# A change to a kernel

A Trainium2 kernel in raw Bass. Each change is traced through the code before it is run; then its result is given, and at the end why.

## The inputs

From the reference program:

~~~python
kernel_name = 'mk_gnn_resnorm_d2_gnn_r8_0d7f06'
~~~

The reference program's inputs, by name, type and shape:

~~~text
x: float32 [12500, 128]
src: int32 [212500]
dst: int32 [212500]
edge_attr_128: float32 [212500, 128]
L0_gnn_WQ: float32 [128, 128]
L0_gnn_WK: float32 [128, 128]
L0_gnn_WV: float32 [128, 128]
L0_gnn_WE: float32 [128, 128]
L0_gnn_bn_gamma: float32 [128]
L0_gnn_bn_beta: float32 [128]
L1_gnn_W: float32 [128, 128]
L1_gnn_att_src: float32 [128]
L1_gnn_att_dst: float32 [128]
L1_gnn_bias_gat: float32 [128]
L1_gnn_W1: float32 [128, 128]
L1_gnn_b1: float32 [128]
L1_gnn_g1: float32 [128]
L1_gnn_be1: float32 [128]
L1_gnn_W2: float32 [128, 128]
L1_gnn_b2: float32 [128]
L1_gnn_g2: float32 [128]
L1_gnn_be2: float32 [128]
~~~

## The kernel

This version passes the check below. Parts that the changes do not touch are left out, as marked.

~~~python
from contextlib import ExitStack
import concourse.bass as bass
from concourse import mybir
F32 = mybir.dt.float32
I32 = mybir.dt.int32
ALU = mybir.AluOpType
ACT = mybir.ActivationFunctionType
AX = mybir.AxisListType.X
P = 128
D = 128
H = 8
DH = D // H
N = 12500
E = 212500
G = 512
NG = -(-N // G)
NP = NG * G
T = G // P
NB = NP // P
CE = 512
K = CE // P
U, V = 8, 16
B = 8
STAGES = 3
NC = -(-(-(-E // CE)) // V) * V
CR = 104
CJ = NC // CR
W = 64
# ... lines 29 to 39 left out
LEAD = 2
# ... lines 41 to 50 left out
    def __init__(self, eng, sem, start=0):
        self.eng, self.sem, self.start, self.n = eng, sem, start, 0
# ... lines 53 to 56 left out
def alone(eng, passed):
    eng.sem_inc(passed, 1)
def lead(eng, sems, by):
    for sem in sems:
        eng.sem_inc(sem, by)
# ... lines 62 to 75 left out
def exists(g):
    return not isinstance(g, int) or g < NG
# ... lines 78 to 98 left out
def window_base(nc, eng, m, c, j):
    base = eng.value_load(m["base_row"][0:1, bass.ds(c, 1)], min_val=0, max_val=N - 1)
    return nc.s_assert_within(base + j * W, 0, N - 1, skip_runtime_bounds_check_because="j*64 is at most the chunk's "
                              "largest destination less base[c]")
# ... lines 103 to 117 left out
def build(nc, xt, xk, src_cols, dst_rows, dst_cols, edges, weights, vectors, out):
    with ExitStack() as ctx:
        def sb(name, shape, dt=F32):
            return ctx.enter_context(nc.sbuf_tensor(name, shape, dt))
# ... lines 122 to 141 left out
        m["ident"] = sb("ident", [P, P])
# ... lines 143 to 145 left out
        m["passed"] = ctx.enter_context(nc.semaphore("passed"))
# ... lines 147 to 162 left out
def edges0(nc, m, xk, src_cols, dst_rows, dst_cols, edges, weights, vectors):
    with ExitStack() as ctx:
        sem = lambda name: counted(nc, ctx, m, name)
        sb = lambda name, shape, dt=F32: ctx.enter_context(nc.sbuf_tensor(name, shape, dt))
        ps = lambda name, shape: ctx.enter_context(nc.psum_tensor(name, shape, F32))
# ... lines 168 to 170 left out
        base_ready, base_stored, base_back = sem("base_ready"), sem("base_stored"), sem("base_back")
        ident_zero, made, step, scratch_free = sem("ident_zero"), sem("made"), sem("pro_step"), sem("scratch_free")
        projected, taken = sem("projected"), sem("taken")
        kv_stored = [sem(f"kv_stored{s}") for s in range(STAGES)]
        q_stored = [sem(f"q_stored{s}") for s in range(2)]
        rows = acc[0:CR, 0, 0:CJ * CE].rearrange("p (j e) -> p j e", e=CE)
        low = acc[0:CR, 0, CJ * CE:2 * CJ * CE].rearrange("p (j e) -> p j e", e=CE)
        rows_i = acc[0:CR, 0, 2 * CJ * CE:3 * CJ * CE].bitcast(I32).rearrange("p (j e) -> p j e", e=CE)
        cols_i = acc[:, 0, 3 * CJ * CE:3 * CJ * CE + NC * K].bitcast(I32).rearrange("p (c k) -> p c k", k=K)
        nodes_x = acc[:, 1, :].rearrange("p (g k q) -> p g k q", k=T, q=P)
        base_f = sb("base_f", [P, CJ])
        base_i = sb("base_i", [P, CJ], I32)
        far_f = sb("far_f", [P, CJ])
        far_i = sb("far_i", [P, CJ], I32)
        base_all_i = sb("base_all_i", [P, NC], I32)
        base_all = sb("base_all", [P, NC])
        far_row = sb("far_row", [P, NC + 1])
        kv_out = sb("kv_out", [P, STAGES, T, 2 * D])
        q_out = sb("q_out", [P, 2, T, D])
        kv_rows = m["kv_table"].rearrange("(g p k) d -> g p (k d)", k=T, p=P)
        q_rows = m["q_table"].rearrange("(g p k) d -> g p (k d)", k=T, p=P)
        src_in = [sem(f"src_in{i}") for i in range(2)]
        edge_in = [sem(f"edge_in{u}") for u in range(4)]
        window_in = [sem(f"window_in{u}") for u in range(4)]
        kv_in = m["rows_in"][0:U]
# ... lines 196 to 203 stand in the diff
        eat = sb("eat", [P, 4, CE])
        qw = sb("qw", [W, 4, D])
        local = sb("local", [W, 4, CE])
        line = sb("line", [P, 1])
        kv = sb("kv_g", [P, U, K, ROW0])
        hot = sb("hot", [P, 4, K, W])
        hott = sb("hott", [W, 2, CE])
        prod = sb("prod", [P, CE])
        score = sb("score", [P, 2, K * H])
        sums = sb("sums", [W, 2, D + H])
        ps_pair = ps("ps_pair", [P, 2, 2, CE])
        ps_eh = ps_pair[:, 0].rearrange("p b (k d) -> p b k d", d=D)
        ps_q = ps_pair[:, 1].rearrange("p b (k d) -> p b k d", d=D)
        ps_sum = ps("ps_sum", [P, 2, CE // 2])
        ps_turn = ps("ps_turn", [P, 2, CE])
        ps_iota = ps("ps_iota", [P, CE])[:, 0:W]
        regs = ctx.enter_context(ExitStack())
        block = ctx.enter_context(nc.Block())
        @block.sync
        def _(sp):
            sp.dma_start(rows_i, dst_rows.rearrange("(p j) e -> p j e", j=CJ)).then_inc(rows_in, 16)
            sp.dma_start(cols_i, dst_cols).then_inc(cols_in, 16)
            def load_src(first, i):
                sp.dma_start(idx[:, i], src_cols[:, bass.ds(first, B * K)]).then_inc(src_in[i], 16)
# ... lines 228 to 241 left out
                sp.wait_ge(taken, 2 * g + 2)
                sp.dma_start(kv_rows[g], kv_out[:, g % STAGES].rearrange("p k d -> p (k d)")).then_inc(kv_stored[g % STAGES], 16)
            sp.wait_ge(local_ready, 1)
            sp.dma_start(m["local_table"].rearrange("(p j) e -> p j e", j=CJ), low).then_inc(local_stored, 16)
            for g in range(6):
                store_kv(g)
            sp.wait_ge(base_stored, 32)
            sp.dma_start(m["base_row"][0:1, 0:NC], m["base_table"].unsqueeze(0)).then_inc(base_back, 16)
            sp.dma_start(m["base_row"][FAR_ROW:FAR_ROW + 1, 0:NC], m["far_table"].unsqueeze(0)).then_inc(base_back, 16)
            sp.dma_start(base_all_i[:], m["base_table"].partition_broadcast(P)).then_inc(base_back, 16)
            for g in range(6, NG):
                store_kv(g)
            sp.wait_ge(local_stored, 16)
            for u in range(4):
                load_local(u, u)
                load_edges(u, u)
            for g in range(NG):
                sp.wait_ge(taken, 2 * NG + g + 1)
                sp.dma_start(q_rows[g], q_out[:, g % 2].rearrange("p k d -> p (k d)")).then_inc(q_stored[g % 2], 16)
            sp.wait_ge(base_back, 48)
            for s in range(2):
                sp.wait_ge(q_stored[s], 16 * ((NG + 1 - s) // 2))
            load_bases(sp, m, bases[0:4], 0)
            for u in range(4):
                load_window(u, u)
# ... lines 267 to 273 stand in the diff
                    load_window(v, v)
                if v % B == 5 and not (peeled and c + 11 >= NC):
                    sp.wait_ge(kv_in[7], landed(c, v % U, 16 * K, U))
                    load_src((c - v) * K + (v // B + 2) * (B * K), v // B)
            over_chunks(sp, body, NC, V)
        @block.gpsimd
        def _(pool):
            nc.gpsimd.memset(m["ident"][:], 0.0).then_inc(ident_zero, 1)
            pool.wait_ge(ident_zero, 1)
            nc.gpsimd.affine_select(out=m["ident"][:], in_=m["ident"][:], compare_op=ALU.not_equal, fill=1.0,
                                    base=0, pattern=[[-1, P]], channel_multiplier=1).then_inc(made, 1)
            nc.gpsimd.iota(m["iota"][:], pattern=[[1, W]], base=0, channel_multiplier=0,
                           allow_small_or_imprecise_dtypes=True).then_inc(made, 1)
            nc.gpsimd.iota(m["shifts"][:], pattern=[[W, SHIFTS]], base=0, channel_multiplier=0,
                           allow_small_or_imprecise_dtypes=True).then_inc(made, 1)
            nc.gpsimd.memset(m["power"][:], -0.5).then_inc(made, 1)
            nc.gpsimd.iota(line[:], pattern=[[0, 1]], base=0, channel_multiplier=1,
                           allow_small_or_imprecise_dtypes=True).then_inc(made, 1)
            pool.wait_ge(scratch_free, 1)
            pool.wait_ge(local_stored, 16)
            nc.gpsimd.memset(acc[:, 0], 0.0).then_inc(clear, 1)
            def gather(c, v, last=False):
                u, i = v % U, v // B
                if u == 0:
                    pool.wait_ge(src_in[i], landed(c, v, 16, V))
                alone(pool, m["passed"])
                for k in range(-(-LAST // P) if last else K):
                    nc.gpsimd.indirect_dma_start(
                        out=kv[:, u, k, 0:2 * D], out_offset=None, in_=m["kv_table"],
                        in_offset=bass.IndirectOffsetOnAxis(ap=idx[:, i, u * K + k:u * K + k + 1],
                                                            axis=0)).then_inc(kv_in[u], 16)
            for s in range(STAGES):
                pool.wait_ge(kv_stored[s], 16 * (-(-(NG - s) // STAGES)))
            for u in range(U):
                gather(u, u)
            def body(c, v, peeled):
                pool.wait_ge(summed, c + 1 + LEAD)
                gather(c + U, (v + U) % V, peeled and c + U == NC - 1)
            over_chunks(pool, body, NC - U, V)
            pool.wait_ge(made, 5)
# ... lines 314 to 320 stand in the diff
                for piece, (first, end) in enumerate(XK_PIECES):
                    if g == first:
                        pe.wait_ge(xk_in[piece], 16)
                if g >= 2:
                    pe.wait_ge(taken, 2 * g - 2)
                for k in range(T):
                    mm = nc.tensor.matmul(ps_pair[:, g % 2, k // 2, at(k % 2, 2 * D)], nodes_x[:, g, k], wkv, start=True, stop=True)
                    if k % 2 == 1:
                        mm.then_inc(projected, 1)
            for g in range(NG):
                pe.wait_ge(taken, 2 * NG - 2 + g // 2 * 2 if g < 4 else 2 * NG + g - 3)
                for k in range(T):
                    mm = nc.tensor.matmul(ps_pair[:, 1 - g % 4 // 2, g % 2, at(k, D)], nodes_x[:, g, k], m["w"][:, WQ], start=True, stop=True)
                mm.then_inc(projected, 1)
            pe.wait_ge(made, 5)
            pe.wait_ge(taken, 3 * NG)
            def spread_out(c, u, first=False):
                b = u % 2
                pe.wait_ge(edge_in[u % 4], landed(c, u % 4, 16, 4))
                if not first:
                    pe.wait_ge(gated, c - 1 + LEAD)
                for k in range(K):
                    nc.tensor.matmul(ps_eh[:, b, k], eat[:, u % 4, at(k, P)], m["w"][:, WE], start=True, stop=True)
                pe.wait_ge(window_in[u % 4], landed(c, u % 4, 16, 4))
# ... lines 345 to 351 stand in the diff
                pe.wait_ge(valued, c + 1)
                pe.wait_ge(sums_out, c - 1 + LEAD)
                for k in range(K):
                    mm = nc.tensor.matmul(ps_sum[0:W, b, 0:D + H], hot[:, u % 4, k], kv[:, u, k, D:ROW0],
                                          start=(k == 0), stop=(k == K - 1))
                mm.then_inc(summed, 1)
            def turn_sums(c, u):
# ... lines 359 to 365 stand in the diff
            spread_out(0, 0, True)
            spread_out(1, 1, True)
            def body(c, u, peeled):
                sum_up(c, u)
                if not (peeled and c + 2 >= NC):
                    spread_out(c + 2, (u + 2) % U)
                turn_sums(c, u)
            over_chunks(pe, body, NC, U)
        @block.scalar
        def _(act):
            act.dma_start(m["w"][:], weights).then_inc(weights_in, 16)
            for piece, (first, end) in enumerate(XK_PIECES):
                act.dma_start(acc[:, 1, first * G:end * G], xk[:, first * G:end * G]).then_inc(xk_in[piece], 16)
            act.dma_start(m["vec"][:], vectors).then_inc(weights_in, 16)
            lead(act, [sums_out], LEAD)
            for g in range(NG):
                if g >= STAGES:
                    act.wait_ge(kv_stored[g % STAGES], 16 * (g // STAGES))
                for half in range(2):
                    act.wait_ge(projected, 2 * g + half + 1)
                    nc.scalar.activation(kv_out[:, g % STAGES, 2 * half:2 * half + 2].rearrange("p k d -> p (k d)"),
                                         ps_pair[:, g % 2, half], ACT.Identity).then_inc(taken, 1)
            for g in range(NG):
                if g >= 2:
                    act.wait_ge(q_stored[g % 2], 16 * (g // 2))
# ... lines 391 to 393 left out
            def keep_sums(c, u):
                b = u % 2
                act.wait_ge(summed, c + 1 + LEAD)
                act.wait_ge(turned, c - 1 + LEAD)
                nc.scalar.copy(sums[:, b], ps_sum[0:W, b, 0:D + H]).then_inc(sums_out, 1)
            def weigh(c, u):
                act.wait_ge(scored, c + 1)
# ... lines 401 to 409 left out
        def _(dve):
# ... lines 411 to 421 left out
            nc.vector.tensor_tensor(low, rows, base_f[0:CR, :].unsqueeze(2).to_broadcast([CR, CJ, CE]),
                                    ALU.subtract).then_inc(local_ready, 1)
            dve.wait_ge(cols_in, 16)
            do(nc.vector.tensor_copy(m["dst_local"][:], cols_i))
            dve.sem_inc(scratch_free, 1)
            dve.wait_ge(base_back, 48)
            do(nc.vector.tensor_copy(base_all[:], base_all_i[:]))
            do(nc.vector.tensor_tensor(m["dst_local"][:], m["dst_local"][:],
                                       base_all[:].unsqueeze(2).to_broadcast([P, NC, K]), ALU.subtract))
            reach = far_row[FAR_ROW:FAR_ROW + 1]
            do(nc.vector.tensor_copy(reach[:, 0:NC], m["base_row"][FAR_ROW:FAR_ROW + 1, 0:NC]))
            do(nc.vector.tensor_reduce(reach[:, NC:NC + 1], reach[:, 0:NC], AX, ALU.max))
            do(nc.vector.tensor_copy(m["base_row"][FAR_ROW:FAR_ROW + 1, NC:NC + 1], reach[:, NC:NC + 1]))
            dve.wait_ge(made, 5)
            do(nc.vector.memset(ps_turn[:, :, 0:2 * W], 0.0))
            do(nc.vector.tensor_copy(ps_iota, m["iota"][:]))
            lead(dve, [gated, added], LEAD)
            def one_hot(c, u):
                nc.vector.tensor_tensor(hot[:, u % 4],
                                        m["dst_local"][:, bass.ds(c, 1), :].rearrange("p a k -> p (a k)")
                                        .unsqueeze(2).to_broadcast([P, K, W]),
                                        ps_iota.unsqueeze(1).to_broadcast([P, K, W]),
                                        ALU.is_equal).then_inc(hot_ready, 1)
            def one_hot_turned(c, u):
                dve.wait_ge(local_in[u % 4], landed(c, u % 4, 16, 4))
                nc.vector.tensor_scalar(hott[:, u % 2], local[:, u % 4], line[0:W], None, ALU.is_equal).then_inc(hott_ready, 1)
            def attend(c, u):
# ... lines 449 to 455 stand in the diff
                dve.wait_ge(mult, c * 2 + 1)
                nc.vector.tensor_tensor(prod[:], prod[:], flat(ps_eh[:, b]), ALU.mult).then_inc(gated, 1)
                dve.wait_ge(gated, c + 1 + LEAD)
                nc.vector.tensor_reduce(score[:, b], prod[:].rearrange("p (h d) -> p h d", d=DH), AX,
                                        ALU.add).then_inc(mult, 1)
                dve.wait_ge(mult, c * 2 + 2)
                nc.vector.tensor_scalar(score[:, b], score[:, b], CLIP, -CLIP, ALU.min, ALU.max).then_inc(scored, 1)
            def value(c, u):
                dve.wait_ge(weighed, c + 1)
                values = kv[:, u, :, D:2 * D].rearrange("p k (h d) -> p k h d", d=DH)
                nc.vector.tensor_tensor(values, values, kv[:, u, :, 2 * D:ROW0].unsqueeze(3).to_broadcast([P, K, H, DH]),
                                        ALU.mult).then_inc(valued, 1)
            bases = base_registers(dve, regs, U, "dve0_base")
            def add_up(c, u):
                b = u % 2
                window = acc[:, 0:2, bass.ds(known_base(nc, dve, bases[u]), W)]
                dve.wait_ge(turned, c + 1 + LEAD)
                dve.wait_ge(added, c + LEAD)
                nc.vector.tensor_tensor(window, window, ps_turn[:, b, 0:2 * W].rearrange("p (a w) -> p a w", w=W),
                                        ALU.add).then_inc(added, 1)
            for c in range(3):
                one_hot(c, c)
            one_hot_turned(0, 0)
            one_hot_turned(1, 1)
# ... lines 480 to 497 left out
def far_windows0(nc, m, src_cols, edges):
    with ExitStack() as ctx:
        sem = lambda name: counted(nc, ctx, m, name)
        sb = lambda name, shape, dt=F32: ctx.enter_context(nc.sbuf_tensor(name, shape, dt))
        ps = lambda name, shape: ctx.enter_context(nc.psum_tensor(name, shape, F32))
        src_in, edge_in, kv_in = sem("far0_src_in"), sem("far0_edge_in"), sem("far0_kv_in")
        hot_ready, turned, copied = sem("far0_hot_ready"), sem("far0_turned"), sem("far0_copied")
        spread, scored, weighed = sem("far0_spread"), sem("far0_scored"), sem("far0_weighed")
        valued, summed, added, step = sem("far0_valued"), sem("far0_summed"), sem("far0_added"), sem("far0_step")
# ... lines 507 to 527 left out
        def _(pool):
            def body(c, j, visit):
                pool.wait_ge(src_in, visit * 16)
                alone(pool, m["passed"])
# ... lines 532 to 537 left out
        def _(pe):
            def body(c, j, visit):
                pe.wait_ge(edge_in, visit * 32)
                pe.wait_ge(hot_ready, visit)
                alone(pe, m["passed"])
                for k in range(K):
                    mm = nc.tensor.transpose(ps_hott[0:W, at(k, P)], hot[:, k], m["ident"][:])
                mm.then_inc(turned, 1)
                pe.wait_ge(copied, visit)
                alone(pe, m["passed"])
                for k in range(K):
                    nc.tensor.matmul(ps_q[:, k], hott[:, at(k, P)], qw[:], start=True, stop=True)
                for k in range(K):
                    mm = nc.tensor.matmul(ps_eh[:, k], eat[:, at(k, P)], m["w"][:, WE], start=True, stop=True)
                mm.then_inc(spread, 1)
                pe.wait_ge(valued, visit)
                alone(pe, m["passed"])
                for k in range(K):
                    nc.tensor.matmul(ps_sum[:, 0:W], kv[:, k, D:2 * D], hot[:, k], start=(k == 0), stop=(k == K - 1))
                for k in range(K):
                    mm = nc.tensor.matmul(ps_sum[0:H, W:2 * W], pex[:, k], hot[:, k], start=(k == 0), stop=(k == K - 1))
                mm.then_inc(summed, 1)
            over_far_windows(pe, m, body)
        @block.scalar
        def _(act):
            def body(c, j, visit):
                act.wait_ge(turned, visit)
                nc.scalar.copy(hott[:], ps_hott[0:W, :]).then_inc(copied, 1)
                act.wait_ge(scored, visit)
# ... lines 567 to 569 left out
        def _(dve):
            dve.sem_inc(step, 4)
            def body(c, j, visit):
                do = Steps(dve, step, visit * 4).ordered
                do(nc.vector.tensor_tensor(nodes[:], m["iota"][:], m["shifts"][:, bass.ds(j, 1)].to_broadcast([P, W]),
                                           ALU.add))
                nc.vector.tensor_tensor(hot[:], m["dst_local"][:, bass.ds(c, 1), :].rearrange("p a k -> p (a k)")
                                        .unsqueeze(2).to_broadcast([P, K, W]),
                                        nodes[:].unsqueeze(1).to_broadcast([P, K, W]),
                                        ALU.is_equal).then_inc(hot_ready, 1)
                dve.wait_ge(spread, visit)
# ... lines 581 to 584 left out
                nc.vector.tensor_scalar(score[:], score[:], CLIP, -CLIP, ALU.min, ALU.max).then_inc(scored, 1)
                dve.wait_ge(weighed, visit)
                values = kv[:, :, D:2 * D].rearrange("p k (h d) -> p k h d", d=DH)
                nc.vector.tensor_tensor(values, values, pex[:].unsqueeze(3).to_broadcast([P, K, H, DH]),
# ... lines 589 to 591 left out
                dve.wait_ge(summed, visit)
# ... lines 593 to 596 left out
def batch_norm_scale(nc, do, mv, rstd, scale, shift, gamma, beta):
    do(nc.vector.tensor_tensor(scale, rstd, gamma, ALU.mult))
    do(nc.vector.tensor_tensor(shift, mv[:, 0:1], scale, ALU.mult))
    return nc.vector.tensor_tensor(shift, beta, shift, ALU.subtract)
# ... lines 601 to 611 left out
def nodes0(nc, m, xt):
    with ExitStack() as ctx:
        done_with, m["used"] = m["used"], []
        sem = lambda name: counted(nc, ctx, m, name)
        sb = lambda name, shape, dt=F32: ctx.enter_context(nc.sbuf_tensor(name, shape, dt))
        ps = lambda name, shape: ctx.enter_context(nc.psum_tensor(name, shape, F32))
# ... lines 618 to 629 left out
        rate, both = m["rate"], m["both"]
        inv = sb("inv", [P, NB * H])
        stats = sb("bn_slices", [P, NG, 6])
        mv, scale, shift = sb("bn_mv", [P, 2]), sb("bn_scale", [P, 1]), sb("bn_shift", [P, 1])
# ... lines 634 to 681 left out
        def _(pe):
            nc.tensor.matmul(ps_wide[:, 0, 0:D], w[:, W1G], m["ident"][:], start=True, stop=True).then_inc(wt_turned, 1)
            def turn_den(piece):
                first, end = DEN_PIECES[piece]
                for i in range((end - first) * T):
                    mm = nc.tensor.matmul(ps_rows[:, piece, at(i, H)], acc[0:H, 1, at(first * T + i, P)],
                                          m["ident"][0:H, 0:H], start=True, stop=True)
                mm.then_inc(den_turned, 1)
            def spread_inv(g):
# ... lines 691 to 693 left out
                for k in range(T):
                    mm = nc.tensor.matmul(ps_wide[:, g % 2, at(k, P)], y[:, g % 4, at(k, P)], m["ident"][:], start=True, stop=True)
                mm.then_inc(inv_spread, 1)
# ... lines 697 to 712 left out
            def variance(g):
# ... lines 714 to 716 left out
                for k in range(T):
                    mm = nc.tensor.matmul(ps_small[:, g % 2, k:k + 1], sq[:, g % 2, at(k, P)], over_d[:], start=True, stop=True)
                mm.then_inc(var_made, 1)
            def multiply(g):
# ... lines 721 to 723 left out
                for k in range(T):
                    mm = nc.tensor.matmul(ps_xl[:, g % 2 * T + k, 0:ROW1], third[:, at(g * T + k, P)], waug[:],
                                          start=True, stop=True)
                mm.then_inc(rows_made, 1)
            centre(0)
            nc.tensor.matmul(ps_small[:, 0, 0:1], centre_w[:], shift[:], start=True, stop=True).then_inc(ct_made, 1)
# ... lines 730 to 739 left out
        def _(act):
            act.wait_ge(wt_turned, 1)
            nc.scalar.copy(w1gt[:], ps_wide[:, 0, 0:D]).then_inc(wt_copied, 1)
            for g in range(NG):
# ... lines 744 to 748 left out
                nc.scalar.copy(y[:, g % 4].rearrange("p (b d) -> p b d", d=DH),
                               inv[:, at(g, T * H)].unsqueeze(2).to_broadcast([P, T * H, DH])).then_inc(inv_wide, 1)
# ... lines 751 to 758 left out
        def _(dve):
            do = Steps(dve, h_step).ordered
            nc.vector.memset(over_d[:], 1.0 / D).then_inc(prepared, 1)
            nc.vector.tensor_scalar(centre_w[:], m["ident"][:], 1.0 / D, None, ALU.subtract).then_inc(prepared, 1)
# ... lines 763 to 805 left out
            def scale_rows(g):
# ... lines 807 to 809 left out
                    dve.wait_ge(row_out[g % 4], 16 * (g // 4))
                    dve.wait_ge(aside, g - 3)
                nc.vector.tensor_tensor(xl[:, g % 4], ps_xl[:, at(g % 2, T), 0:ROW1],
                                        rate[:, at(g, T)].unsqueeze(2).to_broadcast([P, T, ROW1]), ALU.mult).then_inc(scaled, 1)
            do(nc.vector.tensor_tensor(shift[:], mv[:, 0:1], scale[:], ALU.mult))
            nc.vector.tensor_tensor(shift[:], vec[:, BETA0:BETA0 + 1], shift[:], ALU.subtract).then_inc(shift_ready, 1)
            add_x(0)
            dve.wait_ge(ct_made, 1)
            nc.vector.tensor_copy(ct[:], ps_small[:, 0, 0:1]).then_inc(ct_ready, 1)
            add_x(1)
            add_x(2)
            for g in range(NG):
                add_eps(g)
                if exists(g + 3):
                    add_x(g + 3)
                if g >= 1:
                    scale_rows(g - 1)
            scale_rows(NG - 1)
def edges1(nc, m, src_cols):
    with ExitStack() as ctx:
        sem = lambda name: ctx.enter_context(nc.semaphore(name))
        sb = lambda name, shape, dt=F32: ctx.enter_context(nc.sbuf_tensor(name, shape, dt))
        ps = lambda name, shape: ctx.enter_context(nc.psum_tensor(name, shape, F32))
        src_in = [sem(f"src1_in{i}") for i in range(2)]
        ad_in = [sem(f"ad_in{u}") for u in range(U)]
# ... lines 835 to 842 stand in the diff
        self_step, self_ready, self_spread, self_kept = sem("self_step"), sem("self_ready"), sem("self_spread"), sem("self_kept")
        rate_spread, x1_ready, row_turned, row_kept = sem("rate_spread"), sem("x1_ready"), sem("row_turned"), sem("row_kept")
        x1_stored = [sem(f"x1_stored{b}") for b in range(NG // 5)]
        ones_set = sem("ones_set1")
        idx = sb("idx1", [P, 2, B * K], I32)
        adw = sb("adw", [P, U, W])
        xg = sb("xg", [P, V, K, ROW1])
        ones = m["w"][:, WQ]
        raw, off, pw = m["raw"], m["off"], m["pw"]
        top = sb("top", [P, 2, W])
        col = sb("col", [W, 2])
        newm = sb("newm", [P, 2, W])
        drop = sb("drop", [P, 2, W])
        pws = sb("pws", [P, 2, W])
        ps_lg = ps("ps_lg", [P, 4, G])
        lg, fade = ps_lg[:, :, 0:K * W].rearrange("p b (k w) -> p b k w", w=W), ps_lg[:, :, K * W:(K + 1) * W]
        ps_tops = ps("ps_tops", [P, 2, G])
        ps_top, ps_max = ps_tops[:, :, 0:P], ps_tops[:, :, P:P + W]
        ps_sum = ps("ps_sum1", [P, 2, CE // 2])
        ps_iota = ps("ps_iota1", [P, G])[:, 0:W]
        regs = ctx.enter_context(ExitStack())
        block = ctx.enter_context(nc.Block())
        acc, third = m["acc"], m["third"]
        rate, both, self_logit = m["rate"], m["both"], m["self_logit"]
        x1t = acc[:, 1].rearrange("p (g n) -> p g n", n=G)
        ad = off.rearrange("p k w -> p (k w)")[0:NB, 0:P]
        @block.sync
        def _(sp):
# ... lines 871 to 889 left out
            def body(c, u, peeled):
                if u % U == 0 and not (peeled and c + U >= NC):
                    load_bases(sp, m, bases, c + U)
                sp.wait_ge(largest, c + 1)
# ... lines 894 to 902 left out
        def _(pool):
            def gather(c, u, last=False):
                if u % B == 0:
                    pool.wait_ge(src_in[u // B], landed(c, u, 16, V))
                alone(pool, m["passed"])
# ... lines 908 to 914 left out
            def body(c, u, peeled):
                pool.wait_ge(summed, c + 1 + LEAD)
# ... lines 917 to 919 left out
        def _(pe):
            lead(pe, [summed], LEAD)
            nc.tensor.matmul(ps_tops[0:NB, 0, 0:P], both[:, :, 1], m["ident"][:], start=True, stop=True).then_inc(ad_turned, 1)
            def spread_rate(g):
                if g >= 2:
                    pe.wait_ge(x1_ready, g - 1)
                for k in range(T):
                    mm = nc.tensor.matmul(ps_lg[:, g % 2, at(k, P)], rate[:, g * T + k:g * T + k + 1].to_broadcast([P, P]),
                                          m["ident"][:], start=True, stop=True)
                mm.then_inc(rate_spread, 1)
            def spread_self(g):
                pe.wait_ge(self_ready, 1)
                if g >= 2:
                    pe.wait_ge(self_kept, g - 1)
                for k in range(T):
                    mm = nc.tensor.matmul(ps_lg[:, 2 + g % 2, at(k, P)],
                                          self_logit[:, g * T + k:g * T + k + 1].to_broadcast([P, P]),
                                          m["ident"][:], start=True, stop=True)
                mm.then_inc(self_spread, 1)
            def turn_row(g):
                pe.wait_ge(x1_ready, g + 1)
                if g == 0:
                    pe.wait_ge(ad_copied, 1)
                if g >= 2:
                    pe.wait_ge(row_kept, g - 1)
                nc.tensor.matmul(ps_tops[:, g % 2], m["w"][:, W1G], x1t[:, g], start=True, stop=True).then_inc(row_turned, 1)
            spread_rate(0)
            for g in range(NG):
                spread_self(g)
                if exists(g + 1):
                    spread_rate(g + 1)
                turn_row(g)
# ... lines 952 to 963 stand in the diff
                for k in range(K):
                    nc.tensor.matmul(ps_sum[:, b, 0:W], xg[:, u, k, 0:D], pw[:, b, k], start=(k == 0), stop=(k == K - 1))
                nc.tensor.matmul(ps_sum[:, b, W:2 * W], ones, pws[:, b], start=True, stop=True).then_inc(summed, 1)
            for c in range(3):
                turn_top(c, c)
                spread_max(c, c)
            turn_top(3, 3)
            sum_up(0, 0)
            def body(c, u, peeled):
                if not (peeled and c + 3 >= NC):
                    spread_max(c + 3, (u + 3) % V)
                if not (peeled and c + 4 >= NC):
                    turn_top(c + 4, (u + 4) % V)
                if not (peeled and c + 1 >= NC):
                    sum_up(c + 1, (u + 1) % V)
            over_chunks(pe, body, NC, V)
        @block.scalar
        def _(act):
            lead(act, [weighed], LEAD)
            act.wait_ge(ad_turned, 1)
            nc.scalar.copy(ad, ps_tops[0:NB, 0, 0:P]).then_inc(ad_copied, 1)
            for g in range(NG):
                act.wait_ge(self_spread, g + 1)
                act.wait_ge(x1_ready, g + 1)
# ... lines 988 to 991 left out
            def weigh(c, u, j, first=False):
                b = u % 2
                base = known_base(nc, act, bases[j])
                act.wait_ge(shifted, c + 1)
                if not first:
                    act.wait_ge(summed, c - 1 + LEAD)
# ... lines 998 to 1000 left out
            def logits(c, u, first=False):
                if not first:
                    act.wait_ge(weighed, c - 3 + LEAD)
                act.wait_ge(ad_in[u % U], landed(c, u % U, 16, U))
                short = 16 * (K - -(-LAST // P)) if isinstance(c, int) and c == NC - 1 else 0
# ... lines 1006 to 1024 left out
        def _(dve):
# ... lines 1026 to 1047 left out
            dve.wait_ge(ad_stored, 16)
            def find_off(c, u):
                t = raw[:, u % 4]
                dve.wait_ge(summed_logit, c + 1)
                nc.vector.scalar_tensor_tensor(lg[:, u % 4], t, SLOPE, t, ALU.mult, ALU.max).then_inc(leaky, 1)
                nc.vector.tensor_tensor(off[:], m["dst_local"][:, bass.ds(c, 1), :].rearrange("p a k -> p (a k)")
                                        .unsqueeze(2).to_broadcast([P, K, W]),
                                        ps_iota.unsqueeze(1).to_broadcast([P, K, W]),
                                        ALU.not_equal).then_inc(off_ready, 1)
            def mask(c, u):
                t = lg[:, u % 4]
                dve.wait_ge(off_ready, c + 1)
                dve.wait_ge(leaky, c + 1)
                nc.vector.scalar_tensor_tensor(t, off[:], MASKED, t, ALU.mult, ALU.add).then_inc(masked, 1)
            def find_top(c, u):
                dve.wait_ge(masked, c + 1)
                nc.vector.tensor_reduce(top[:, u % 2], lg[:, u % 4].rearrange("p k w -> p w k"), AX,
                                        ALU.max).then_inc(largest, 1)
            def max_column(c, u):
                b = u % 2
                dve.wait_ge(turned, c + 1)
                nc.vector.tensor_reduce(col[:, b:b + 1], ps_top[0:W, b, 0:P], AX, ALU.max).then_inc(column, 1)
            bases = base_registers(dve, regs, U + 2, "dve1_base")
            def new_max(c, u, j, first=False):
                b = u % 2
# ... lines 1073 to 1079 stand in the diff
                b = u % 2
                dve.wait_ge(max_step, c + 1)
                nc.vector.tensor_tensor(drop[:, b], running, newm[:, b], ALU.subtract)
                nc.vector.tensor_tensor(lg[:, u % 4], lg[:, u % 4], newm[:, b].unsqueeze(1).to_broadcast([P, K, W]),
                                        ALU.subtract).then_inc(shifted, 1)
            def sum_slots(c, u):
                dve.wait_ge(weighed, c + 1 + LEAD)
                nc.vector.tensor_reduce(pws[:, u % 2], pw[:, u % 2].rearrange("p k w -> p w k"), AX,
                                        ALU.add).then_inc(slots_summed, 1)
            def rescale(c, u, j):
                window = acc[:, 0:2, bass.ds(known_base(nc, dve, bases[j]), W)]
                dve.wait_ge(weighed, c + 1 + LEAD)
                nc.vector.tensor_tensor(window, window, fade[:, u % 4].unsqueeze(1).to_broadcast([P, 2, W]),
                                        ALU.mult).then_inc(rescaled, 1)
                return window
            def add_up(c, u, window):
                dve.wait_ge(rescaled, c + 1)
                dve.wait_ge(summed, c + 1 + LEAD)
# ... lines 1098 to 1115 stand in the diff
                if u == 0:
                    load_bases(dve, m, bases[0:U] if peeled else bases, c)
                if not done(3):
                    max_column(c + 3, (u + 3) % U)
                if not done(4):
                    find_off(c + 4, (u + 4) % U)
                if not done(2):
                    running = new_max(c + 2, (u + 2) % U, u + 2)
                if not done(4):
                    mask(c + 4, (u + 4) % U)
                if not done(2):
                    shift(c + 2, (u + 2) % U, running)
                window = rescale(c, u, u)
                if not done(4):
                    find_top(c + 4, (u + 4) % U)
                add_up(c, u, window)
                if not done(1):
                    sum_slots(c + 1, (u + 1) % U)
                dve.wait_ge(added, c + 1)
            over_chunks(dve, body, NC, U)
def far_windows1(nc, m, src_cols):
    with ExitStack() as ctx:
        sem = lambda name: ctx.enter_context(nc.semaphore(name))
        sb = lambda name, shape, dt=F32: ctx.enter_context(nc.sbuf_tensor(name, shape, dt))
        ps = lambda name, shape: ctx.enter_context(nc.psum_tensor(name, shape, F32))
        ones_set = sem("far1_ones_set")
        src_in, ad_in, xl_in = sem("far1_src_in"), sem("far1_ad_in"), sem("far1_xl_in")
        summed_logit, largest, turned = sem("far1_summed_logit"), sem("far1_largest"), sem("far1_turned")
        column, spread, shifted = sem("far1_column"), sem("far1_spread"), sem("far1_shifted")
        weighed, summed, added, step = sem("far1_weighed"), sem("far1_summed"), sem("far1_added"), sem("far1_step")
# ... lines 1146 to 1152 left out
        col = sb("far1_col", [W, 1])
        ps_top, ps_max, ps_sum = ps("far1_ps_top", [P, G]), ps("far1_ps_max", [P, G]), ps("far1_ps_sum", [P, CE])
# ... lines 1155 to 1165 left out
        def _(pool):
            def body(c, j, visit):
                pool.wait_ge(src_in, visit * 16)
                alone(pool, m["passed"])
# ... lines 1170 to 1175 left out
        def _(pe):
            pe.wait_ge(ones_set, 1)
            def body(c, j, visit):
                pe.wait_ge(largest, visit)
                alone(pe, m["passed"])
                nc.tensor.transpose(ps_top[0:W, 0:P], top[:], m["ident"][:]).then_inc(turned, 1)
                pe.wait_ge(column, visit)
                nc.tensor.matmul(ps_max[:, 0:W], col[:].to_broadcast([W, P]), m["ident"][0:W, 0:W],
                                 start=True, stop=True).then_inc(spread, 1)
# ... lines 1185 to 1187 left out
                for k in range(K):
                    mm = nc.tensor.matmul(ps_sum[:, W:2 * W], ones[:], pw[:, k], start=(k == 0), stop=(k == K - 1))
                mm.then_inc(summed, 1)
            over_far_windows(pe, m, body)
        @block.scalar
        def _(act):
            def body(c, j, visit):
# ... lines 1195 to 1200 left out
                act.wait_ge(shifted, visit)
# ... lines 1202 to 1206 left out
        def _(dve):
            nc.vector.memset(ones[:], 1.0).then_inc(ones_set, 1)
            dve.sem_inc(step, 6)
            def body(c, j, visit):
                do = Steps(dve, step, visit * 6).ordered
                do(nc.vector.tensor_tensor(nodes[:], m["iota"][:], m["shifts"][:, bass.ds(j, 1)].to_broadcast([P, W]),
                                           ALU.add))
                do(nc.vector.tensor_tensor(off[:], m["dst_local"][:, bass.ds(c, 1), :].rearrange("p a k -> p (a k)")
                                           .unsqueeze(2).to_broadcast([P, K, W]),
                                           nodes[:].unsqueeze(1).to_broadcast([P, K, W]), ALU.not_equal))
# ... lines 1217 to 1219 left out
                nc.vector.tensor_reduce(top[:], lg[:].rearrange("p k w -> p w k"), AX, ALU.max).then_inc(largest, 1)
                dve.wait_ge(turned, visit)
                nc.vector.tensor_reduce(col[:], ps_top[0:W, 0:P], AX, ALU.max).then_inc(column, 1)
                base = window_base(nc, dve, m, c, j)
                running = third[:, bass.ds(base, W)]
                dve.wait_ge(spread, visit)
                do(nc.vector.tensor_tensor(newm[:], running, ps_max[:, 0:W], ALU.max))
                nc.vector.tensor_tensor(drop[:], running, newm[:], ALU.subtract)
                nc.vector.tensor_tensor(lg[:], lg[:], newm[:].unsqueeze(1).to_broadcast([P, K, W]),
                                        ALU.subtract).then_inc(shifted, 1)
                window = acc[:, 0:2, bass.ds(base, W)]
                dve.wait_ge(weighed, visit)
                do(nc.vector.tensor_tensor(window, window, fade[:].unsqueeze(1).to_broadcast([P, 2, W]), ALU.mult))
                dve.wait_ge(summed, visit)
# ... lines 1234 to 1237 left out
def nodes1(nc, m, out):
    with ExitStack() as ctx:
        sem = lambda name: ctx.enter_context(nc.semaphore(name))
        sb = lambda name, shape, dt=F32: ctx.enter_context(nc.sbuf_tensor(name, shape, dt))
        ps = lambda name, shape: ctx.enter_context(nc.psum_tensor(name, shape, F32))
# ... lines 1243 to 1264 left out
        scale, shift, dev = sb("scale1", [P, 2]), sb("shift1", [P, 2]), sb("dev1", [P, 2])
# ... lines 1266 to 1301 left out
        def _(pe):
# ... lines 1303 to 1317 left out
            for g in range(NG):
# ... lines 1319 to 1324 left out
                for k in range(T):
                    nc.tensor.matmul(ps_y[:, g % 4, k], third[:, at(g * T + k, P)], centre2[:], start=True, stop=False)
                    mm = nc.tensor.matmul(ps_y[:, g % 4, k], r[:, g % 4, at(k, P)], centre1[:], start=False, stop=True)
                mm.then_inc(y_turned, 1)
        @block.scalar
        def _(act):
            def hidden(g):
                if g >= 4:
                    act.wait_ge(lin2, g - 3)
                nc.scalar.activation(r[:, g % 4, 0:SG], acc[:, 0, at(g, SG)], ACT.Relu, bias=shift[:, 0:1],
# ... lines 1335 to 1347 left out
            def last_relu(g):
                if g >= 4:
                    act.wait_ge(y_turned, g - 3)
                nc.scalar.activation(r[:, g % 4], acc[:, 1, at(g, G)], ACT.Relu, bias=shift[:, 1:2],
# ... lines 1352 to 1365 left out
        def _(dve):
            dve.wait_ge(bias_made, 1)
            nc.vector.tensor_tensor(bias[:], ps_bias[:, 0:1], vec[:, B1:B1 + 1], ALU.add).then_inc(bias_ready, 1)
            nc.vector.tensor_scalar(centre1[:], m["ident"][:], 1.0 / D, None, ALU.subtract).then_inc(centres_made, 1)
            nc.vector.tensor_scalar(centre2[:], m["ident"][:], 1.0 / D, 2.0, ALU.subtract, ALU.mult).then_inc(centres_made, 1)
# ... lines 1371 to 1397 left out
            do(nc.vector.tensor_tensor(shift[:, 0:1], mean[:], scale[:, 0:1], ALU.mult))
            do(nc.vector.tensor_tensor(shift[:, 0:1], vec[:, BE1:BE1 + 1], shift[:, 0:1], ALU.subtract))
            nc.vector.scalar_tensor_tensor(shift[:, 0:1], bias[:], scale[:, 0:1], shift[:, 0:1], ALU.mult, ALU.add).then_inc(scaled, 1)
# ... lines 1401 to 1420 left out
            batch_norm_scale(nc, do, mv[:, 1], dev[:, 1:2], scale[:, 1:2], shift[:, 1:2], vec[:, G2:G2 + 1],
# ... lines 1422 to 1431 left out
            def normalise(g):
# ... lines 1433 to 1435 left out
                nc.vector.tensor_tensor(xo[:, g % 3], ps_y[:, g % 4], lrs[:, g % 2].unsqueeze(2).to_broadcast([P, T, D]),
# ... lines 1437 to 1470 left out
~~~

## The check

Each version is built for the chip and then run in the instruction-level simulator with its race detector on. The run must end, and the outputs must be finite and agree with the reference within bounds. A version can fail by a data race, a semaphore race, a deadlock, NaN or inf, wrong values, a read of memory that it has not written, or a refusal by the build. The simulator fills memory that was never written with NaN and refuses most reads of bytes that still belong to an earlier tile.

## Change 1, to the kernel above

~~~diff
--- before.py
+++ after.py
@@ -196,8 +196,8 @@
         local_in = [sem(f"local_in{u}") for u in range(4)]
         local_ready, local_stored, line_made = sem("local_ready"), sem("local_stored"), sem("line_made")
         hot_ready, hott_ready = sem("hot_ready"), sem("hott_ready")
-        sums_out, turned = sem("sums_out"), sem("sums_turned")
-        spread, gated, scored = sem("spread"), sem("gated"), sem("scored")
+        sums_out, turned = sem("sums_out"), sem("spread_and_turned")
+        gated, scored = sem("gated"), sem("scored")
         weighed, valued, summed, added = sem("weighed"), sem("valued"), sem("summed"), sem("added")
         mult, clear = sem("mult"), sem("cleared")
         idx = sb("idx", [P, 2, B * K], I32)
@@ -267,7 +267,7 @@
             def body(c, v, peeled):
                 if v == 0:
                     load_bases(sp, m, bases[0:V - 4] if peeled else bases, c + 4)
-                sp.wait_ge(spread, c + 1 + LEAD)
+                sp.wait_ge(turned, c + 1)
                 if not (peeled and c + 4 >= NC):
                     load_local(c + 4, v)
                     load_edges(c + 4, v)
@@ -314,7 +314,7 @@
             pool.wait_ge(clear, 1)
         @block.tensor
         def _(pe):
-            lead(pe, [spread, summed, turned], LEAD)
+            lead(pe, [summed], LEAD)
             wkv = m["w"][:, WK:WV + 1, :].rearrange("p a d -> p (a d)")
             pe.wait_ge(weights_in, 32)
             for g in range(NG):
@@ -345,7 +345,8 @@
                 pe.wait_ge(hott_ready, c + 1)
                 for k in range(K):
                     mm = nc.tensor.matmul(ps_q[:, b, k], hott[:, b, at(k, P)], qw[:, u % 4], start=True, stop=True)
-                mm.then_inc(spread, 1)
+                if first:
+                    mm.then_inc(turned, 1)
             def sum_up(c, u):
                 b = u % 2
                 pe.wait_ge(hot_ready, c + 1)
@@ -359,7 +360,6 @@
                 b = u % 2
                 pe.wait_ge(sums_out, c + 1 + LEAD)
                 pe.wait_ge(added, c - 1 + LEAD)
-                alone(pe, m["passed"])
                 nc.tensor.matmul(ps_turn[:, b, 0:W], sums[:, b, 0:D], m["ident"][0:W, 0:W], start=True, stop=True)
                 nc.tensor.matmul(ps_turn[0:H, b, W:2 * W], sums[:, b, D:D + H], m["ident"][0:W, 0:W],
                                  start=True, stop=True).then_inc(turned, 1)
@@ -449,7 +449,7 @@
                 b = u % 2
                 short = 16 * (K - -(-LAST // P)) if isinstance(c, int) and c == NC - 1 else 0
                 flat = lambda v: v.rearrange("p k d -> p (k d)")
-                dve.wait_ge(spread, c + 1 + LEAD)
+                dve.wait_ge(turned, c + 1)
                 dve.wait_ge(kv_in[u], landed(c, u, 16 * K, U) - short)
                 nc.vector.tensor_tensor(prod[:].rearrange("p (k d) -> p k d", d=D), ps_q[:, b],
                                         kv[:, u, :, 0:D], ALU.mult).then_inc(mult, 1)
@@ -835,8 +835,8 @@
         xl_in = m["rows_in"]
         past = [16 * K * (NC // U) - (16 * (K - 1) if u == U - 1 else 0) if u < U else 0 for u in range(V)]
         summed_logit, leaky, off_ready, masked = sem("summed_logit"), sem("leaky"), sem("off_ready"), sem("masked")
-        largest, turned, column = sem("largest"), sem("max_turned"), sem("max_column")
-        spread, max_step, shifted = sem("max_spread"), sem("max_step"), sem("shifted")
+        largest, turned, column = sem("largest"), sem("max_turned_and_spread"), sem("max_column")
+        max_step, shifted = sem("max_step"), sem("shifted")
         weighed, summed, rescaled, added, set_up = sem("weighed1"), sem("summed1"), sem("rescaled"), sem("added1"), sem("set_up")
         max_written, slots_summed = sem("max_written"), sem("slots_summed")
         ad_turned, ad_copied, ad_stored = sem("ad_turned"), sem("ad_copied"), sem("ad_stored")
@@ -952,12 +952,13 @@
             pe.wait_ge(row_kept, NG)
             def turn_top(c, u):
                 pe.wait_ge(largest, c + 1)
-                alone(pe, m["passed"])
                 nc.tensor.matmul(ps_top[0:W, u % 2, 0:P], top[:, u % 2], m["ident"][:], start=True, stop=True).then_inc(turned, 1)
             def spread_max(c, u):
                 pe.wait_ge(column, c + 1)
-                nc.tensor.matmul(ps_max[:, u % 2, 0:W], col[:, u % 2:u % 2 + 1].to_broadcast([W, P]),
-                                 m["ident"][0:W, 0:W], start=True, stop=True).then_inc(spread, 1)
+                mm = nc.tensor.matmul(ps_max[:, u % 2, 0:W], col[:, u % 2:u % 2 + 1].to_broadcast([W, P]),
+                                      m["ident"][0:W, 0:W], start=True, stop=True)
+                if isinstance(c, int) and c == NC - 1:
+                    mm.then_inc(turned, 1)
             def sum_up(c, u):
                 b = u % 2
                 pe.wait_ge(slots_summed, c + 1)
@@ -1073,7 +1074,7 @@
                 running = third[:, bass.ds(known_base(nc, dve, bases[j]), W)]
                 if not first:
                     dve.wait_ge(max_written, c)
-                dve.wait_ge(spread, c + 1)
+                dve.wait_ge(turned, c + 2)
                 nc.vector.tensor_tensor(newm[:, b], running, ps_max[:, b, 0:W], ALU.max).then_inc(max_step, 1)
                 return running
             def shift(c, u, running):
@@ -1098,18 +1099,16 @@
                 nc.vector.tensor_tensor(window, window, ps_sum[:, u % 2, 0:2 * W].rearrange("p (a w) -> p a w", w=W),
                                         ALU.add).then_inc(added, 1)
             load_bases(dve, m, bases[0:2], 0)
-            for c in range(2):
+            for c in range(4):
+                if c >= 1:
+                    max_column(c - 1, c - 1)
                 find_off(c, c)
+                if c >= 2:
+                    running = new_max(c - 2, c - 2, c - 2, c == 2)
                 mask(c, c)
+                if c >= 2:
+                    shift(c - 2, c - 2, running)
                 find_top(c, c)
-                max_column(c, c)
-                shift(c, c, new_max(c, c, c, c == 0))
-            for c in range(2, 4):
-                find_off(c, c)
-                mask(c, c)
-                find_top(c, c)
-                if c == 2:
-                    max_column(c, c)
             sum_slots(0, 0)
             def body(c, u, peeled):
                 done = lambda ahead: peeled and c + ahead >= NC
~~~

### Trace

1. Hunks in order.
 - edges0 semaphores: `spread` disappears; `turned` is renamed `spread_and_turned`.
 - SP body: `spread >= c+3` becomes `turned >= c+1`. It guards `local`, `eat` and `qw`, slot c%4.
 - PE lead: `[spread, summed, turned]` becomes `[summed]`.
 - `spread_out`: increments `turned` only if `first`.
 - `turn_sums`: `alone` is removed.
 - `attend`: waits `turned >= c+1`. It reads `ps_q` and `ps_eh`, bank b.
 - edges1 semaphores: `spread` disappears; `turned` is renamed.
 - `turn_top`: `alone` is removed. `spread_max`: increments `turned` only for c = NC-1.
 - `new_max`: waits `turned >= c+2`.
 - DVE prologue of edges1: reordered into one skewed loop over c = 0..3.

2. edges0 counts. LEAD = 2 and NC = 416 (416 chunks, 26 times 16). PE order is `spread_out(0,0,True)`, `spread_out(1,1,True)`, then for each c: `sum_up(c)`, `spread_out(c+2)`, `turn_sums(c)`. `turned` becomes 1 and 2 from the first two, then 3 after `turn_sums(0)`, and c+3 after `turn_sums(c)`. All increments come from PE matmuls. The Trainium skill's TensorE page says matmuls start and complete in program order, so each value has one possible source.

3. Old readers of `turned`. `keep_sums` waits `c-1+LEAD` = c+1. For c=0 and 1 that is 1 and 2, now met by the two first spreads rather than the lead; `sums` is fresh there. For c=2 it is 3, which is `turn_sums(0)`, the last reader of `sums[:,0]`. `add_up` waits c+3, which is exactly `turn_sums(c)`. The constants still match without the lead.

4. New readers. `attend(0)` waits 1 and `attend(1)` waits 2, the matching spreads. `attend(2)` waits 3: `turn_sums(0)`, issued after `spread_out(2)`. `attend(200)` waits 201: `turn_sums(198)`, after `spread_out(200)` in body 198. `attend(415)` waits 416: `turn_sums(413)`, after `spread_out(415)` in body 413, where c+2 = 415 < 416 so it is issued. Completion in order makes both `ps_q` and `ps_eh` full. Bodies 414 and 415 skip the spread but still increment; the final count is 418, as before.

5. SP reuse. `load_local(c+4)`, `load_edges(c+4)` and `load_window` overwrite slot c%4. `turned >= c+1` implies `spread_out(c)` completed, so `eat` and `qw` were read. `spread_out(c)` waited `hott_ready >= c+1`, so `local` was read by `one_hot_turned(c)`. The overwrite is ordered after every reader.

6. Is a cycle made in edges0? `attend(c)` now also needs `turn_sums(c-2)`, hence `keep_sums(c-2)` on ACT and, through `added >= c-3+LEAD`, `add_up(c-4)` on DVE. Formerly `attend(c)` already sat behind `sum_up(c-2)`, since `spread_out(c)` follows it on PE, so `value(c-2)` already had to precede. A new cycle would need ACT to run `weigh(c)` before `keep_sums(c-2)`, or DVE to run `attend(c)` before `add_up(c-4)`. Those loop bodies (401 to 409, 480 to 497) are left out. The visible depths, two `sums` slots and two `score` slots, give no sign of such a lag. This one stays open as a small residue.
 SP at c needs `turn_sums(c-2)`, while `spread_out(c+2)` needs the load made at SP trip c-2; that points backwards only.

7. PSUM in edges0. `spread_out(c+2)` still waits `gated >= c+1+LEAD`, which is `gated` of chunk c, before refilling bank b. `ps_turn` still waits on `added`. DVE now reads `ps_q` later than before, never earlier, and the refill is gated on that read. No bank overlap arises.

8. `alone` is `eng.sem_inc(passed, 1)`. In `turn_sums` the waits on `sums_out` and `added` remain, and in `turn_top` the wait on `largest` remains. Does the stationary load need the separate instruction? `spread_max` has `pe.wait_ge(column, c + 1)` straight before a matmul whose stationary operand is the just-written `col`: the same form. The removed line was not itself a completion wait. No printed wait names `passed`. Whether an unseen one does cannot be told.

9. edges1 counts. PE order is `turn_top(0)`, `spread_max(0)`, `turn_top(1)`, `spread_max(1)`, `turn_top(2)`, `spread_max(2)`, `turn_top(3)`, `sum_up(0)`; then for each c: `spread_max(c+3)`, `turn_top(c+4)`, `sum_up(c+1)`. `turned` = c+1 after `turn_top(c)`. `new_max(c)` waits c+2, meaning `turn_top(c+1)`, which follows `spread_max(c)`. For c=415 it needs 417: `turn_top(415)` gives 416 and `spread_max(415)` gives 417. That spread runs in body 412, in the last stretch, where the guard expects the integer chunk; `over_chunks` is not printed, but `logits` uses the same integer test for its last chunk. `max_column(415)` waits 416, and `spread_max(415)` itself waits `column >= 416`, so it cannot fill that count early.

10. DVE prologue by hand.
 - c=0: find_off, mask, find_top of 0; `largest`=1. PE gives turned=1.
 - c=1: `max_column(0)` waits 1, column=1; find_top(1), largest=2. PE runs `spread_max(0)` and `turn_top(1)`; turned=2.
 - c=2: `max_column(1)` waits 2; find_off(2); `new_max(0)` waits 2, met; mask(2); shift(0); find_top(2), largest=3. turned=3.
 - c=3: `max_column(2)` waits 3; find_off(3); `new_max(1)` waits `max_written` 1 and turned 3; mask(3); shift(1); find_top(3). turned=4.
 - Body 0: `max_column(3)` waits 4, `new_max(2)` waits 4, both met.
 In general `max_column(c+3)` already waits c+4 at the top of body c, so `new_max(c+2)` adds no dependency.

11. Could `find_off(2)` wait on a `logits(2)` that ACT issues only after `weigh(0)`? Now `find_off(2)` precedes `shift(0)`, so that order would block. ACT's prologue (1006 to 1024) is left out. `logits(c)` has `weighed, c - 3 + LEAD`, which for c=3 is 2, the lead itself: four logits fit before any `weigh`. The four `lg` banks agree with that. `max_written` 1 needs no later DVE step than `shift(0)` as far as printed lines show.

12. Buffers in the new order. `find_top(2)` rewrites `top[:,0]` after `max_column(0)` saw `turn_top(0)` finish. `max_column(2)` rewrites `col[:,0]` after turned=3, so `spread_max(0)` is done. `off` is rewritten by `find_off(c)` after `find_top(c-1)` waited `masked`, so mask(c-1) is finished. `bases[0:2]` is loaded before `new_max` uses j=0 and 1.

13. Shared banks: `ps_top` and `ps_max` lie in one bank per parity. While `new_max(0)` reads bank 0, PE can run `spread_max(1)` in bank 1; `turn_top(2)`, bank 0, waits `largest >= 3`, set by find_top(2) after `shift(0)` waited `max_step`. While `new_max(1)` reads bank 1, `spread_max(2)` uses bank 0 and `turn_top(3)` waits find_top(3), after shift(1). In body c, `turn_top(c+4)` waits on a find_top behind `shift(c+2)`. Every same-bank pair is closed.

14. Weighing: no printed line yields a race, wrong count or cycle. The residue is deadlock through the unseen ACT and DVE orders of steps 6 and 11. The riskiest new access is `new_max` reading `ps_max` without its own increment; it is closed by `dve.wait_ge(turned, c + 2)` with `turn_top(c+1)` behind `spread_max(c)`, and by the extra `mm.then_inc(turned, 1)` at NC-1. The forecast is a pass.

Verdict before the run: it passes the check (chance of passing: 85 in 100).

### Result

The version passed the check. It also gave the right result on a Trainium2 chip.

## Why change 1 passed

A near version failed with a data race:

~~~text
PsumBankConflict: PSUM bank conflict (core 0): PE WRITE(ps_tops) and the earlier DVE READ(ps_tops) both use PSUM bank 4, partitions 0-31, and nothing orders them: the earlier instruction is DVE instruction #3535 and engine PE is only synchronized with DVE instructions through #3534.
Prior Instruction I-7784 : DVE TensorTensor out=[dt.float32@newm_set:[[128, 128], [1, 64]]] in=[dt.float32@third_set:R[DVE_tmp_7787][[12800, 128], [1, 64]], dt.float32@ps_tops_set+128:[[1024, 128], [1, 64]]] op=AluOpType.max  update:S[max_step]++1
[cut]
~~~

From that version to this one:

~~~diff
--- before.py
+++ after.py
@@ -1101,11 +1101,13 @@
             load_bases(dve, m, bases[0:2], 0)
             for c in range(4):
-                find_off(c, c)
-                mask(c, c)
-                find_top(c, c)
                 if c >= 1:
                     max_column(c - 1, c - 1)
+                find_off(c, c)
                 if c >= 2:
-                    shift(c - 2, c - 2, new_max(c - 2, c - 2, c - 2, c == 2))
+                    running = new_max(c - 2, c - 2, c - 2, c == 2)
+                mask(c, c)
+                if c >= 2:
+                    shift(c - 2, c - 2, running)
+                find_top(c, c)
             sum_slots(0, 0)
             def body(c, u, peeled):
~~~

The easiest place to break is the rewritten `edges1` prologue. `ps_top` and `ps_max` are columns of the same `ps_tops` bank for each parity, so PE writing `ps_top` for chunk c+2 must not meet DVE reading `ps_max` for chunk c.

The near version called `find_top(2)` before `new_max(0)`. That raised `largest` to 3, the value that `turn_top(2)` waits for, while the read of bank parity 0 was still to come. The message shows this read: a `max` with `ps_tops_set+128`, updating `max_step`, DVE #3535, while PE was synchronized only through #3534. The PE writer is not printed; it is likely `turn_top(2)`. #3534 is likely `max_column(1)`, which `spread_max(1)` waits for.

Now `shift(0)` waits `dve.wait_ge(max_step, c + 1)` before `find_top(2)` is issued, so `largest` = 3 implies the read has finished. The body keeps this order: `shift(c + 2)` precedes `find_top(c + 4)`.

The PSUM page gives the rule: two engines on the same bank and quadrant need ordering even at different addresses. The merged count also holds: `new_max` waits c+2, which `turn_top(c+1)` supplies behind `spread_max(c)`, and the increment for `NC - 1` supplies 417 at the end.

The trace in hindsight. Step 13 decided it: it names the shared bank and closes `turn_top(2)` by `find_top(2)` after `shift(0)` has waited `max_step`, the very order the near version lacked.

Step 10 has one overreach: "`new_max(c+2)` adds no dependency". In body 413 `max_column(416)` is skipped, so `new_max(415)` waits alone for 417; step 9 had supplied that count.

Steps 6, 8 and 11 rested partly on left-out lines. The run ending settles their deadlock doubts for this version, and the right values on a chip show no harm seen from dropping `alone`.

To carry over. When a software-pipelined prologue is reordered, check for each PSUM bank shared by two tensors that the signal releasing the next PE write is raised only once the last DVE read of that bank has completed, even at other columns.
